# A change to a kernel

A Trainium2 kernel in raw Bass. Each change is traced through the code before it is run; then its result is given, and at the end why.

## The inputs

From the reference program:

~~~python
kernel_name = 'mk_early_fusion_d1_tok_img512_r4_22b54b'
~~~

The reference program's inputs, by name, type and shape:

~~~text
x: float32 [8, 3, 112, 112]
txt: float32 [8, 128, 128]
L0_tok_W_patch: float32 [768, 128]
L0_tok_b_patch: float32 [128]
L0_tok_pos_embed: float32 [1, 49, 128]
L0_tok_W_coord: float32 [128, 8]
L0_tok_b_coord: float32 [8]
L0_tok_W_spinor: float32 [128, 4]
L0_tok_b_spinor: float32 [4]
L0_tok_W_embed: float32 [8, 128]
L0_tok_b_embed: float32 [128]
L0_tok_ln_gamma: float32 [128]
L0_tok_ln_beta: float32 [128]
L0_tok_W_out: float32 [128, 128]
L0_tok_b_out: float32 [128]
L0_attn_W_qkv: float32 [128, 384]
L0_attn_b_qkv: float32 [384]
L0_attn_W_out: float32 [128, 128]
L0_attn_b_out: float32 [128]
L0_attn_decay_logits: float32 [8]
L0_attn_ln_g: float32 [128]
L0_attn_ln_b: float32 [128]
L0_ffn_attn_w: float32 [128, 1]
L0_ffn_attn_b: float32 [1]
L0_ffn_gate_w: float32 [128, 8]
L0_ffn_gate_b: float32 [8]
L0_ffn_w1: float32 [8, 128, 512]
L0_ffn_b1: float32 [8, 512]
L0_ffn_w2: float32 [8, 512, 128]
L0_ffn_b2: float32 [8, 128]
~~~

## The kernel

This version passes the check below. Parts that the changes do not touch are left out, as marked.

~~~python
from contextlib import ExitStack
import numpy as np
import concourse.bass as bass
from concourse import mybir
F32 = mybir.dt.float32
I32 = mybir.dt.int32
U32 = mybir.dt.uint32
ALU = mybir.AluOpType
ACT = mybir.ActivationFunctionType
AX_X = mybir.AxisListType.X
BATCH, CHANNELS, IMAGE, PATCH = 8, 3, 112, 16
GRID = IMAGE // PATCH
PATCHES = GRID * GRID
PATCH_DIM = CHANNELS * PATCH * PATCH
PATCH_CHUNKS = PATCH_DIM // 128
TEXT = 128
D = 128
COORDS, SPINOR = 8, 4
SPINOR_AT = 32
SEQ = PATCHES + TEXT
COLS = BATCH * SEQ
TOK_COLS = BATCH * PATCHES
TOK_HALF = TOK_COLS // 2
HEADS = 8
HEAD = D // HEADS
EXPERTS, HIDDEN, TOP = 8, 512, 2
HID_CHUNKS = HIDDEN // 128
EPS = 1e-5
PER = 2
GROUPS = BATCH // PER
GC = PER * SEQ
BANK = 512
LO = 128
HI = SEQ - LO
UNITS = BATCH * TOP
WARM_UPS = 10
LATE_GROUPS = (GROUPS - 2, GROUPS - 1)
TEXT_A, TEXT_B, IMG_A, IMG_B = range(4)
SET_COLS = (BATCH // 2 * TEXT, BATCH // 2 * TEXT, TOK_HALF, TOK_HALF)
SET_AT = [sum(SET_COLS[:n]) for n in range(5)]
MATS = [("center", D), ("ones_mean", D), ("coord_spinor", D), ("pos", PATCHES), ("embed", D), ("spinor_sum", D), ("tok_out", D), ("qkv", 3 * D), ("attn_out", D), ("gate", EXPERTS),
        ("bias_v", D), ("bias_gate", EXPERTS),
         ("block_ones", D), ("causal", LO), ("causal_hi", HI), ("position", SEQ),
        ("diag", BATCH * TOP), ("head_mask", HEADS)]
VECS = ["b_patch", "b_coord_spinor", "b_embed", "tok_gamma", "tok_beta", "b_tok_out", "b_q", "b_k", "b_attn_out",
        "decay", "attn_gamma", "attn_beta", "pool_w", "pool_b"]
EARLY = 6
AT = {}
for _name, _n in MATS[:EARLY] + [(_v, 1) for _v in VECS] + MATS[EARLY:]:
    AT[_name] = (sum(n for _, n in AT.values()), _n)
PARAM_COLS = sum(n for _, n in AT.values())
EARLY_COLS = AT[MATS[EARLY][0]][0]
W1_AT, W2_AT, B1_AT, B2_AT = 0, HIDDEN, 2 * HIDDEN, 2 * HIDDEN + HID_CHUNKS
EXPERT_COLS = B2_AT + 1
def build(nc, patches, text, w_patch, params, experts, out):
    ctx = ExitStack()
    with ctx:
        def sb(name, shape, dt=F32):
            return ctx.enter_context(nc.sbuf_tensor(name, shape, dt))
        def sem(name):
            return ctx.enter_context(nc.semaphore(name))
        prm = sb("prm", [128, PARAM_COLS])
        patch_in = sb("patch_in", [128, 2, PATCH_CHUNKS, TOK_HALF])
        patch_w = sb("patch_w", [128, PATCH_CHUNKS, D])
        expert_w = sb("expert_w", [128, EXPERTS, EXPERT_COLS])
        x_tok = sb("x_tok", [128, 2, TOK_HALF])
        coord_spin = sb("coord_spin", [128, 2, TOK_HALF])
# ... lines 68 to 87 left out
        decay_k = sb("decay_k", [128, SEQ])
        ones = sb("ones", [128, SEQ])
        lam = sb("lam", [128, 8])
        w_out_c = sb("w_out_c", [128, D])
        out_stat = sb("out_stat", [128, 4])
        pool_w128 = sb("pool_w128", [128, 128])
        eps_col = sb("eps_col", [128, 2])
        euler = sb("euler", [PER, EXPERTS])
        v_lo = [sb(f"v_lo{p}", [128, HEADS, 2 * HEAD]) for p in range(2)]
        v_hi = [sb(f"v_hi{p}", [128, HEADS // 2, 2 * HEAD]) for p in range(2)]
# ... lines 98 to 111 left out
        pooled = sb("pooled", [128, BATCH])
        gl = sb("gl", [PER, GROUPS, 5, EXPERTS])
        gate_idx = sb("gate_idx", [PER, GROUPS, EXPERTS], U32)
        gate_cat = sb("gate_cat", [PER, GROUPS, 2, TOP])
        gate_rows = sb("gate_rows", [PER, GROUPS, 2, PER * TOP])
        gate_all = sb("gate_all", [128, UNITS])
        expert_of = sb("expert_of", [1, UNITS], I32)
        w_fix = [q_heads[:, k, 0:EXPERT_COLS] for k in range(4)]
        hid = [q_heads[:, 4 + k, 0:HID_CHUNKS * SEQ].rearrange("p (c l) -> p c l", c=HID_CHUNKS) for k in range(2)]
        eo = [q_heads[:, 6, k * SEQ:(k + 1) * SEQ] for k in range(2)]
        acc = q_heads[:, 7, 0:SEQ]
        out_sb = rden
        ps = ctx.enter_context(nc.psum_tensor("ps", [128, 8 * BANK], F32))
        def P(name):
            at, n = AT[name]
            return prm[:, at:at + n]
        def bank(k, n=GC, rows=slice(0, 128), at=0):
            return ps[rows, k * BANK + at:k * BANK + at + n]
        def hi_rows(n):
            return slice(64 * n, 64 * n + HI)
        def gcols(t, g):
            return t[:, g * GC:(g + 1) * GC]
        def bcols(t, b):
            return t[:, b * SEQ:(b + 1) * SEQ]
        def rcols(t, b):
            return t[:, bass.ds(b * SEQ, SEQ)]
        LO_A, LO_B, TAIL, HIGH, VALUE, AV, POST_X, POST_Y = range(8)
        OUT_BANKS = (VALUE, AV)
        GATE_AT = PER * SEQ
        def post_x(g):
            return VALUE if g == GROUPS - 1 else POST_X
        def post_y(g):
            return AV if g == GROUPS - 1 else POST_Y
        SET_BANKS = ((4, 5, 5, 4), (6, 7, 7, 6), (1, 0, 0, 1), (3, 2, 2, 3))
        def set_view(t, s):
            half = s % 2
            by_batch = t[:, :].rearrange("p (b l) -> p b l", b=BATCH)[:, half * BATCH // 2:(half + 1) * BATCH // 2, :]
            return by_batch[:, :, 0:PATCHES] if s >= IMG_A else by_batch[:, :, PATCHES:SEQ]
        def shaped(flat):
            return flat.rearrange("p (b l) -> p b l", b=BATCH // 2)
        def out_place(u, k):
            if isinstance(u, int) and u < 2:
                return bank(POST_Y, SEQ, at=u * SEQ)
            return bank(OUT_BANKS[k % 2], SEQ)
        def set_bank(s, which):
            return bank(SET_BANKS[s][which], SET_COLS[s])
        def dense(t, s):
            return t[:, SET_AT[s]:SET_AT[s + 1]]
        def set_decay(t, s):
            part = t[:, 0:PATCHES] if s >= IMG_A else t[:, PATCHES:SEQ]
            return part.unsqueeze(1).to_broadcast([128, BATCH // 2, part.shape[1]])
        def tok_bank(a, which):
            return bank(2 * a + which, TOK_HALF)
        patch_w_loaded = sem("patch_w_loaded")
        early_params_loaded = sem("early_params_loaded")
        patches_loaded = [sem(f"patches_loaded{n}") for n in range(2)]
        params_loaded = sem("params_loaded")
# ... lines 169 to 211 left out
        out_var_done = sem("out_var_done")
        out_log = sem("out_log")
        out_rstd_ready = sem("out_rstd_ready")
        h1_centered = sem("h1_centered")
# ... lines 216 to 256 left out
        gate_done = sem("gate_done")
        gates_summed = sem("gates_summed")
        gate_step = [sem(f"gate_step{n}") for n in range(GROUPS)]
        gate_rows_ready = sem("gate_rows_ready")
        gate_bcast_done = sem("gate_bcast_done")
        gates_ready = sem("gates_ready")
        w_fixed = sem("w_fixed")
        block = ctx.enter_context(nc.Block())
        @block.sync
        def _(sp):
# ... lines 267 to 271 left out
            for s in (TEXT_A, TEXT_B):
                sp.wait_ge(q_dec_ready[s], 1)
                for hd in range(HEADS):
                    rows = slice(HEAD * hd, HEAD * hd + HEAD)
                    sp.dma_start(set_view(q_heads[:, hd, :], s)[rows], set_view(q_dec, s)[rows])\
                        .then_inc(q_heads_loaded[2 * s + hd // 4], 16)
                if s == TEXT_A:
                    sp.dma_start(expert_w[:], experts).then_inc(experts_loaded, 16)
            with sp.Fori(0, BATCH) as b:
                at = sp.snap(b * SEQ)
                added = sp.snap(b * TOP + TOP)
                sp.wait_ge(acc_ready, added)
                sp.dma_start(out[:, bass.ds(at, SEQ)], out_sb[:, bass.ds(at, SEQ)]).then_inc(out_stored, 16)
            sp.wait_ge(out_stored, 16 * BATCH)
        @block.gpsimd
        def _(pool):
            nc.gpsimd.memset(q_heads[:, :, :].rearrange("p h (b l) -> p (h b) l", l=SEQ)[:, :, PATCHES:SEQ], 0.0)\
                .then_inc(q_heads_zeroed, 1)
            def decay(s, what):
                if what == "q":
                    pool.wait_ge(q_elu_ready[s], 1)
                    nc.gpsimd.tensor_tensor(set_view(q_dec, s), shaped(dense(q_pos, s)), set_decay(decay_q, s),
                                            ALU.mult).then_inc(q_dec_ready[s], 1)
                else:
                    pool.wait_ge(k_elu_ready[s], 1)
                    nc.gpsimd.tensor_tensor(set_view(k_dec, s), shaped(dense(k_pos, s)), set_decay(decay_k, s),
                                            ALU.mult).then_inc(k_dec_ready[s], 1)
            def multiply_sums(g):
                pool.wait_ge(q_dec_ready[TEXT_A + g // 2], 1)
                pool.wait_ge(q_dec_ready[IMG_A + g // 2], 1)
                pool.wait_ge(k_sum_ready, PER * (g + 1))
                nc.gpsimd.tensor_tensor(gcols(qk_sum, g), gcols(q_dec, g), gcols(k_sum, g),
                                        ALU.mult).then_inc(qk_sum_ready, 1)
# ... lines 305 to 318 left out
        def _(act):
# ... lines 320 to 325 left out
            def square_of_set(s):
                act.wait_ge(ln1_centered[s], 1)
                nc.scalar.activation(dense(sq1, s), set_bank(s, 0), ACT.Square).then_inc(ln1_squared[s], 1)
            def rstd_of_set(s):
                act.wait_ge(ln1_var_done[s], 1)
                nc.scalar.activation(dense(sq1, s), set_bank(s, 1), ACT.Ln, bias=eps_col[:, 0:1])\
                    .then_inc(ln1_log[s], 1)
                act.wait_ge(ln1_log[s], 1)
                nc.scalar.activation(dense(rstd1, s), dense(sq1, s), ACT.Exp, scale=-0.5)\
                    .then_inc(ln1_rstd_ready[s], 1)
            def q_parts(s):
                act.wait_ge(q_done[s], 1)
                nc.scalar.activation(dense(q_exp, s), set_bank(s, 2), ACT.Exp, bias=P("b_q"))\
                    .then_inc(q_parts_ready[s], 1)
                nc.scalar.activation(dense(q_pos, s), set_bank(s, 2), ACT.Relu, bias=P("b_q"))\
                    .then_inc(q_parts_ready[s], 1)
            def k_parts(s):
                act.wait_ge(k_done[s], 1)
                nc.scalar.activation(dense(k_exp, s), set_bank(s, 3), ACT.Exp, bias=P("b_k"))\
                    .then_inc(k_parts_ready[s], 1)
                if s in (TEXT_B, IMG_B):
                    nc.scalar.activation(dense(k_pos, s), set_bank(s, 3), ACT.Relu, bias=P("b_k"))\
                        .then_inc(k_parts_ready[s], 1)
            def decays():
                act.wait_ge(setup_vec, 7)
                nc.scalar.activation(lam[:, 4:5], lam[:, 3:4], ACT.Ln).then_inc(setup_act, 1)
                act.wait_ge(setup_act, 2)
                nc.scalar.mul(lam[:, 5:6], lam[:, 4:5], -1.0).then_inc(setup_act, 1)
                act.wait_ge(setup_act, 3)
                act.wait_ge(params_loaded, 16)
                nc.scalar.activation(decay_q[:], P("position"), ACT.Exp, scale=lam[:, 4:5]).then_inc(decay_ready, 1)
                nc.scalar.activation(decay_k[:], P("position"), ACT.Exp, scale=lam[:, 5:6]).then_inc(decay_ready, 1)
            def spinor_square(a):
                rows = slice(SPINOR_AT, SPINOR_AT + SPINOR)
                act.wait_ge(coords_done, a + 1)
                act.wait_ge(setup_vec, 4)
                nc.scalar.activation(coord_spin[rows, a, :], bank(2 * a + 1, TOK_HALF, rows), ACT.Square,
                                     bias=P("b_coord_spinor")[rows, :]).then_inc(spinor_ready, 1)
            def manifold_bias(a):
                act.wait_ge(manifold_done, a + 1)
                nc.scalar.activation(manifold[:, a, :], tok_bank(a, 0), ACT.Identity, bias=P("b_embed"))\
                    .then_inc(manifold_ready, 1)
            def tok_square(a):
                act.wait_ge(tok_centered, a + 1)
                nc.scalar.activation(tok_sq[:, a, :], tok_bank(a, 0), ACT.Square).then_inc(tok_squared, 1)
            def tok_rstds(a):
                act.wait_ge(tok_var_done, a + 1)
                nc.scalar.activation(tok_log[:, a, :], tok_bank(a, 1), ACT.Ln, bias=eps_col[:, 0:1])\
                    .then_inc(tok_log_ready, 1)
                act.wait_ge(tok_log_ready, a + 1)
                nc.scalar.activation(tok_rstd[:, a, :], tok_log[:, a, :], ACT.Exp, scale=-0.5)\
                    .then_inc(tok_rstd_ready, 1)
# ... lines 378 to 402 left out
            def den_reciprocal(g):
                act.wait_ge(den_done, g + 1)
                nc.scalar.activation(gcols(den_log, g), bank(POST_X + g % 2), ACT.Ln, bias=eps_col[:, 1:2])\
                    .then_inc(den_log_ready, 1)
                act.wait_ge(den_log_ready, g + 1)
                nc.scalar.activation(gcols(rden, g), gcols(den_log, g), ACT.Exp, scale=-1.0)\
                    .then_inc(rden_ready, 1)
            def copy_tail(b):
                act.wait_ge(tail_done, b + 1)
                if b >= 2:
                    act.wait_ge(av_done, b - 1)
                nc.scalar.activation(s_lo[b % 2][:, :, LO:SEQ],
                                     bank(TAIL, HEADS * HI).rearrange("p (a l) -> p a l", a=HEADS),
                                     ACT.Copy).then_inc(tail_copied, 1)
            def square_out(g):
                act.wait_ge(out_done, g + 1)
                nc.scalar.activation(sq2[:, g % 2, :], bank(post_x(g)), ACT.Square, bias=out_stat[:, 3:4])\
                    .then_inc(out_squared, 1)
            def rstd_out(g):
                act.wait_ge(out_var_done, g + 1)
                nc.scalar.activation(sq2[:, g % 2, :], bank(post_y(g)), ACT.Ln, bias=eps_col[:, 0:1])\
                    .then_inc(out_log, 1)
                act.wait_ge(out_log, g + 1)
                nc.scalar.activation(rstd2[:, g % 2, :], sq2[:, g % 2, :], ACT.Exp, scale=-0.5)\
                    .then_inc(out_rstd_ready, 1)
            def square_h1(g):
                act.wait_ge(h1_centered, g + 1)
                nc.scalar.activation(sq2[:, g % 2, :], bank(post_x(g)), ACT.Square).then_inc(h1_squared, 1)
            def rstd_h1(g):
                act.wait_ge(h1_var_done, g + 1)
                nc.scalar.activation(sq2[:, g % 2, :], bank(post_y(g)), ACT.Ln, bias=eps_col[:, 0:1])\
                    .then_inc(h1_log, 1)
                act.wait_ge(h1_log, g + 1)
                nc.scalar.activation(rstd2[:, g % 2, :], sq2[:, g % 2, :], ACT.Exp, scale=-0.5)\
                    .then_inc(h1_rstd_ready, 1)
            def exp_pool(g):
                act.wait_ge(score_bias_ready, g + 1)
                for b in (PER * g, PER * g + 1):
                    nc.scalar.activation(bcols(pool_exp, b), bank(post_x(g), SEQ, at=(b % PER) * SEQ), ACT.Exp,
                                         bias=score_bias[:, b:b + 1], accum_out=exp_sum[:, b:b + 1])\
                        .then_inc(pool_exp_ready, 1)
            def gelu_hidden(u, k):
                if not isinstance(u, int) or u >= 2:
                    act.wait_ge(down_done, u - 1)
                for c in range(HID_CHUNKS):
                    if c % 2 == 0:
                        act.wait_ge(up_done, u * 2 + (c // 2 + 1))
                    nc.scalar.activation(hid[k % 2][:, c, :], bank(2 * (k % 2) + c // 2, SEQ, at=(c % 2) * SEQ),
                                         ACT.Gelu, bias=w_fix[k][:, B1_AT + c:B1_AT + c + 1]).then_inc(hid_ready, 1)
            def exp_gate(g):
                act.wait_ge(gate_shift_ready, g + 1)
                nc.scalar.activation(gl[:, g, 2, :], gl[:, g, 0, :], ACT.Exp, bias=gl[:, g, 1, 0:1],
                                     accum_out=gl[:, g, 1, 1:2]).then_inc(gate_exp_ready, 1)
# ... lines 456 to 490 left out
            def gelu_out(u, k):
                act.wait_ge(down_done, u + 1)
                if not isinstance(u, int) or u >= 2:
                    act.wait_ge(acc_ready, u - 1)
                if isinstance(u, int) and u == 0:
                    act.wait_ge(gate_logits_ready, GROUPS)
                nc.scalar.activation(eo[k % 2], out_place(u, k), ACT.Gelu,
                                     bias=w_fix[k][:, B2_AT:B2_AT + 1]).then_inc(eo_ready, 1)
# ... lines 499 to 508 left out
        def _(dve):
            dve.memset(eps_col[:, 0:1], EPS).then_inc(setup_vec, 1)
            dve.memset(eps_col[:, 1:2], 1e-6).then_inc(setup_vec, 1)
            dve.memset(ones[:], 1.0).then_inc(setup_vec, 1)
            dve.memset(coord_spin[:], 0.0).then_inc(setup_vec, 1)
            dve.memset(euler[:], float(np.e)).then_inc(v_zeroed, 1)
# ... lines 515 to 523 left out
            def projection_weights():
                dve.wait_ge(params_loaded, 16)
                dve.reduce_sum(out_stat[:, 0:1], P("attn_out"), axis=AX_X).then_inc(w_out_step, 1)
                dve.tensor_scalar(pool_w128[:], ones[:, 0:128], P("pool_w"), None, ALU.mult).then_inc(w_out_step, 1)
                dve.wait_ge(w_out_step, 2)
                dve.tensor_scalar(out_stat[:, 1:2], out_stat[:, 0:1], 1.0 / D, None, ALU.mult)\
                    .then_inc(w_out_step, 1)
                dve.wait_ge(w_out_step, 3)
                dve.tensor_scalar(w_out_c[:], P("attn_out"), out_stat[:, 1:2], None, ALU.subtract)\
                    .then_inc(w_out_step, 1)
            def projection_bias():
                dve.wait_ge(v_done, 1)
                dve.tensor_tensor(out_stat[:, 3:4], P("b_attn_out"), bank(VALUE, 1, at=2 * D), ALU.subtract)\
                    .then_inc(w_out_step, 1)
            def decay_tables():
                dve.wait_ge(decay_ready, 2)
                dve.tensor_scalar(decay_q[:], decay_q[:], float(HEAD) ** -0.5, None, ALU.mult)\
                    .then_inc(decay_ready, 1)
                dve.wait_ge(decay_ready, 3)
                dve.tensor_tensor(decay_heads[:], decay_q[:, 0:PATCHES].unsqueeze(1).to_broadcast([128, HEADS, PATCHES]),
                                  P("head_mask").unsqueeze(2).to_broadcast([128, HEADS, PATCHES]), ALU.mult)\
                    .then_inc(decay_ready, 1)
            def add_positions(a):
                dve.wait_ge(early_params_loaded, 16)
                dve.wait_ge(embed_done, a + 1)
                dve.scalar_tensor_tensor(out=shaped(x_tok[:, a, :]), in0=shaped(tok_bank(a, 0)), scalar=P("b_patch"),
                                         in1=P("pos").unsqueeze(1).to_broadcast([128, BATCH // 2, PATCHES]),
                                         op0=ALU.add, op1=ALU.add).then_inc(x_ready, 1)
            def coordinates(a):
                dve.wait_ge(coords_done, a + 1)
                dve.tensor_scalar(coord_spin[0:COORDS, a, :], bank(2 * a + 1, TOK_HALF, slice(0, COORDS)),
                                  P("b_coord_spinor")[0:COORDS, :], None, ALU.add).then_inc(coords_ready, 1)
            def enhance(a):
                dve.wait_ge(manifold_ready, a + 1)
                dve.tensor_tensor(manifold[:, a, :], manifold[:, a, :], tok_bank(a, 1), ALU.mult)\
                    .then_inc(enh_mul, 1)
                dve.wait_ge(enh_mul, a + 1)
                dve.tensor_tensor(x_enh[:, a, :], manifold[:, a, :], x_tok[:, a, :], ALU.add)\
                    .then_inc(enh_ready, 1)
            def tok_normalize(a):
                dve.wait_ge(tok_rstd_ready, a + 1)
                dve.scalar_tensor_tensor(out=tok_n[:, a, :], in0=tok_bank(a, 0), scalar=P("tok_gamma"),
                                         in1=tok_rstd[:, a, :], op0=ALU.mult, op1=ALU.mult).then_inc(tok_mul, 1)
                dve.wait_ge(tok_mul, a + 1)
                dve.tensor_scalar(tok_n[:, a, :], tok_n[:, a, :], P("tok_beta"), None, ALU.add)\
                    .then_inc(tok_normed, 1)
            def tokens_out(a):
                dve.wait_ge(tok_out_done, a + 1)
                dve.tensor_scalar(set_view(h, IMG_A + a), shaped(tok_bank(a, 0)), P("b_tok_out"), None,
                                  ALU.add).then_inc(tok_in_h, 1)
            def normalize_set(s):
                dve.wait_ge(ln1_rstd_ready[s], 1)
                dve.tensor_tensor(set_view(xn, s), shaped(set_bank(s, 0)), shaped(dense(rstd1, s)),
                                  ALU.mult).then_inc(ln1_normed[s], 1)
            def elu_q(s):
                dve.wait_ge(q_parts_ready[s], 2)
                dve.scalar_tensor_tensor(out=dense(q_pos, s), in0=dense(q_exp, s), scalar=1.0, in1=dense(q_pos, s),
                                         op0=ALU.min, op1=ALU.add).then_inc(q_elu_ready[s], 1)
            def spread_heads(s, n):
                heads = slice(4 * n, 4 * n + 4)
                by_batch = q_heads[:, heads, :].rearrange("p h (b l) -> p h b l", b=BATCH)
                half = slice((s - IMG_A) * BATCH // 2, (s - IMG_A + 1) * BATCH // 2)
                dve.wait_ge(q_elu_ready[s], 1)
                for b in range(half.start, half.stop):
                    at = (b - half.start) * PATCHES
                    dve.tensor_tensor(by_batch[:, :, b, 0:PATCHES],
                                      dense(q_pos, s)[:, at:at + PATCHES].unsqueeze(1).to_broadcast([128, 4, PATCHES]),
                                      decay_heads[:, heads, :], ALU.mult).then_inc(q_heads_spread[s - IMG_A], 1)
            def elu_k(s):
                if s in (TEXT_B, IMG_B):
                    dve.wait_ge(k_parts_ready[s], 2)
                else:
                    dve.wait_ge(k_parts_ready[s], 1)
                    dve.tensor_scalar(dense(k_pos, s), set_bank(s, 3), P("b_k"), 0.0, ALU.add, ALU.max)\
                        .then_inc(k_pos_ready[s], 1)
                    dve.wait_ge(k_pos_ready[s], 1)
                dve.scalar_tensor_tensor(out=dense(k_pos, s), in0=dense(k_exp, s), scalar=1.0, in1=dense(k_pos, s),
                                         op0=ALU.min, op1=ALU.add).then_inc(k_elu_ready[s], 1)
            def decay_queries(s):
                dve.wait_ge(q_elu_ready[s], 1)
                dve.tensor_tensor(set_view(q_dec, s), shaped(dense(q_pos, s)), set_decay(decay_q, s),
                                  ALU.mult).then_inc(q_dec_ready[s], 1)
            def decay_keys(s):
                dve.wait_ge(k_elu_ready[s], 1)
                dve.tensor_tensor(set_view(k_dec, s), shaped(dense(k_pos, s)), set_decay(decay_k, s),
                                  ALU.mult).then_inc(k_dec_ready[s], 1)
            def running_sums(a):
                dve.wait_ge(k_dec_ready[TEXT_A + a], 1)
                dve.wait_ge(k_dec_ready[IMG_A + a], 1)
                for b in range(a * BATCH // 2, (a + 1) * BATCH // 2):
                    dve.tensor_tensor_scan(bcols(k_sum, b), ones[:], bcols(k_dec, b), 0.0,
                                           ALU.mult, ALU.add).then_inc(k_sum_ready, 1)
            def add_beta(a):
                half = slice(a * COLS // 2, (a + 1) * COLS // 2)
                dve.wait_ge(text_loaded[a], 16)
                dve.wait_ge(tok_in_h, a + 1)
                dve.tensor_scalar(h_beta[:, half], h[:, half], P("attn_beta"), None, ALU.add)\
                    .then_inc(h_beta_ready, 1)
# ... lines 622 to 645 left out
            def add_value_bias(b):
                dve.wait_ge(v_done, b + 1)
                if b >= 2:
                    dve.wait_ge(av_done, b - 1)
                for rows, at, dst, first in ((slice(0, 128), 0, v_lo[b % 2], 0), (hi_rows(0), D, v_hi[b % 2], 0),
                                             (hi_rows(1), D, v_hi[b % 2], D // 2)):
                    n = dst.shape[1] * HEAD
                    halves = dst[rows, :, :].rearrange("p (j r) (a c) -> p j (r a) c", r=2, a=2)[:, :, 0:4:3, :]
                    dve.tensor_tensor(halves, bank(VALUE, n, rows, at).rearrange("p (j r c) -> p j r c", r=2, c=HEAD),
                                      P("bias_v")[rows, first:first + n].rearrange("p (j r c) -> p j r c", r=2, c=HEAD),
                                      ALU.add).then_inc(v_ready, 1)
            def mask_lo(b, n):
                dve.wait_ge(lo_done, 2 * b + n + 1)
                dve.tensor_tensor(s_lo[b % 2][:, 4 * n:4 * n + 4, 0:LO],
                                  bank(LO_A + n, 4 * LO).rearrange("p (a l) -> p a l", a=4),
                                  P("causal").unsqueeze(1).to_broadcast([128, 4, LO]),
                                  ALU.mult).then_inc(lo_masked, 1)
            def mask_high(b):
                dve.wait_ge(high_done, b + 1)
                for n in range(2):
                    rows = hi_rows(n)
                    dve.tensor_tensor(s_hi[b % 2][rows], bank(HIGH, 4 * HI, rows).rearrange("p (a l) -> p a l", a=4),
                                      P("causal_hi")[rows].unsqueeze(1).to_broadcast([HI, 4, HI]),
                                      ALU.mult).then_inc(high_masked, 1)
            def divide(b):
                dve.wait_ge(rden_ready, b // PER + 1)
                dve.wait_ge(av_done, b + 1)
                dve.tensor_tensor(bcols(att, b), bank(AV, SEQ), bcols(rden, b), ALU.mult).then_inc(att_ready, 1)
            def residual(g):
                dve.wait_ge(out_rstd_ready, g + 1)
                if g >= 2:
                    dve.wait_ge(h1_ready, g - 1)
                dve.scalar_tensor_tensor(out=attn_x[:, g % 2, :], in0=bank(post_x(g)), scalar=out_stat[:, 3:4],
                                         in1=rstd2[:, g % 2, :], op0=ALU.add, op1=ALU.mult).then_inc(out_mul, 1)
                dve.wait_ge(h_beta_ready, g // 2 + 1)
                dve.wait_ge(out_mul, g + 1)
                dve.scalar_tensor_tensor(out=gcols(h1, g), in0=attn_x[:, g % 2, :], scalar=P("attn_gamma"),
                                         in1=gcols(h_beta, g), op0=ALU.mult, op1=ALU.add).then_inc(h1_ready, 1)
            def normalize_h1(g):
                dve.wait_ge(h1_rstd_ready, g + 1)
                dve.tensor_tensor(gcols(xn3, g), bank(post_x(g)), rstd2[:, g % 2, :], ALU.mult).then_inc(h1_normed, 1)
            def score_shifts(g):
                two = slice(PER * g, PER * g + PER)
                dve.wait_ge(score_done, g + 1)
                dve.tensor_reduce(score_neg_max[:, two], bank(post_x(g)).rearrange("p (b l) -> p b l", b=PER),
                                  axis=AX_X, op=ALU.max, negate=True).then_inc(score_max_ready, 1)
                dve.wait_ge(score_max_ready, g + 1)
                dve.tensor_scalar(score_bias[:, two], score_neg_max[:, two], P("pool_b"), P("pool_b"), ALU.subtract,
                                  ALU.add).then_inc(score_bias_ready, 1)
            def pool_group(g):
                two = slice(PER * g, PER * g + PER)
                for b in (PER * g, PER * g + 1):
                    dve.wait_ge(pool_exp_ready, b + 1)
                    dve.scalar_tensor_tensor(out=bcols(pool_prod, b), in0=bcols(xn3, b), scalar=1.0,
                                             in1=bcols(pool_exp, b), op0=ALU.mult, op1=ALU.mult,
                                             accum_out=pooled_raw[:, b:b + 1]).then_inc(pooled_step, 1)
                dve.reciprocal(exp_rsum[:, two], exp_sum[:, two]).then_inc(pooled_step, 1)
                dve.wait_ge(pooled_step, 3 * (g + 1))
                dve.tensor_tensor(pooled[:, two], pooled_raw[:, two], exp_rsum[:, two], ALU.mult)\
                    .then_inc(pooled_ready, 1)
            def gate_logits(g):
                dve.wait_ge(gate_done, g + 1)
                dve.tensor_tensor(gl[:, g, 0, :], bank(POST_Y, EXPERTS, slice(0, PER), at=GATE_AT), P("bias_gate")[0:PER, :],
                                  ALU.add).then_inc(gate_logits_ready, 1)
                dve.wait_ge(gate_logits_ready, g + 1)
                dve.tensor_reduce(gl[:, g, 1, 0:1], gl[:, g, 0, :], axis=AX_X, op=ALU.max, negate=True)\
                    .then_inc(gate_shift_ready, 1)
            def gate_top(*groups):
# ... lines 714 to 730 left out
                        .then_inc(gate_step[g], 1)
                for g in groups:
                    dve.wait_ge(gate_step[g], 5)
                    dve.tensor_copy(gate_cat[:, g, 1, :], gate_idx[:, g, 0:TOP]).then_inc(gate_step[g], 1)
                    dve.reciprocal(gl[:, g, 1, 4:5], gl[:, g, 1, 3:4]).then_inc(gate_step[g], 1)
                for g in groups:
                    dve.wait_ge(gate_step[g], 7)
                    dve.tensor_scalar(gate_cat[:, g, 0, :], gl[:, g, 4, 0:TOP], gl[:, g, 1, 4:5], None, ALU.mult)\
                        .then_inc(gate_step[g], 1)
                for g in groups:
                    dve.wait_ge(gate_step[g], 8)
                    for kind in range(2):
                        dve.tensor_tensor(gate_rows[:, g, kind, :].rearrange("p (b s) -> p b s", s=TOP),
                                          P("diag")[0:PER, 0:PER * TOP].rearrange("p (b s) -> p b s", s=TOP),
                                          gate_cat[:, g, kind, :].unsqueeze(1).to_broadcast([PER, PER, TOP]),
                                          ALU.mult).then_inc(gate_rows_ready, 1)
            def shift_gates(g):
                dve.wait_ge(gate_shift_ready, g + 1)
                dve.tensor_scalar(gl[:, g, 4, :], gl[:, g, 0, :], gl[:, g, 1, 0:1], None, ALU.add)\
                    .then_inc(gates_shifted, 1)
            def sum_gates(g):
                dve.wait_ge(gate_exp_ready, g + 1)
                dve.reduce_sum(gl[:, g, 1, 1:2], gl[:, g, 2, :], axis=AX_X).then_inc(gates_summed, 1)
            def keep_gates(g):
                n = PER * TOP
                dve.wait_ge(gate_bcast_done, g + 1)
                src = POST_X if g == GROUPS - 1 else POST_Y
                dve.tensor_copy(gate_all[:, g * n:(g + 1) * n], bank(src, n, at=GATE_AT)).then_inc(gates_ready, 1)
                dve.tensor_copy(expert_of[:, g * n:(g + 1) * n], bank(src, n, slice(0, 1), at=GATE_AT + n))\
                    .then_inc(gates_ready, 1)
            dve.wait_ge(v_zeroed, 5)
            for b in range(BATCH):
                g = b // 2
                if b == 0:
                    projection_bias()
                add_value_bias(b)
                if b % 2 == 0:
                    mask_lo(b, 0)
                    if g >= 2:
                        normalize_h1(g - 2)
                    mask_lo(b, 1)
                    mask_high(b)
                    if g >= 2:
                        score_shifts(g - 2)
                    if b >= 1:
                        divide(b - 1)
                    if g >= 3:
                        gate_top(g - 3)
                else:
                    if g >= 2:
                        pool_group(g - 2)
                    mask_lo(b, 0)
                    if g >= 3:
                        keep_gates(g - 3)
                    mask_lo(b, 1)
                    if g >= 1 and b < BATCH - 1:
                        residual(g - 1)
                    mask_high(b)
                    if g >= 2:
                        gate_logits(g - 2)
                    divide(b - 1)
                    if b == BATCH - 1:
                        residual(g - 1)
                if b == 0:
                    elu_q(TEXT_B)
                    elu_k(TEXT_B)
                    elu_q(IMG_B)
                    elu_k(IMG_B)
                elif b == 1:
                    decay_keys(IMG_B)
                    running_sums(1)
                elif b == 2:
                    spread_heads(IMG_B, 0)
                    add_beta(0)
                elif b == 3:
                    spread_heads(IMG_B, 1)
                elif b == 4:
                    add_beta(1)
            last = GROUPS - 1
            def fetch(u, k):
                if not isinstance(u, int) or u >= 4:
                    dve.wait_ge(eo_ready, u - 3)
                e = dve.value_load(expert_of[0:1, bass.ds(u, 1)], min_val=0, max_val=EXPERTS - 1)
                dve.tensor_copy(w_fix[k], expert_w[:, bass.ds(e, 1), :].rearrange("p a n -> p (a n)"))\
                    .then_inc(w_fixed, 1)
            def combine(b, u):
                dve.wait_ge(eo_ready, u + 1)
                dve.scalar_tensor_tensor(out=acc, in0=eo[0], scalar=gate_all[:, bass.ds(u, 1)],
                                         in1=rcols(h1, b), op0=ALU.mult, op1=ALU.add).then_inc(acc_ready, 1)
            def combine_last(b, u):
                dve.wait_ge(acc_ready, u)
                dve.wait_ge(eo_ready, u + 1)
                dve.scalar_tensor_tensor(out=rcols(out_sb, b), in0=eo[1], scalar=gate_all[:, bass.ds(u, 1)],
                                         in1=acc, op0=ALU.mult, op1=ALU.add).then_inc(acc_ready, 1)
                dve.wait_ge(acc_ready, u + 1)
# ... lines 826 to 836 left out
            normalize_h1(last)
            keep_gates(last - 2)
            score_shifts(last)
            pool_group(last - 1)
# ... lines 841 to 855 left out
            fetch(7, 3)
            keep_gates(last - 1)
            keep_gates(last)
            dve.wait_ge(gates_ready, 2 * GROUPS)
            with dve.Fori(1, UNITS // 4 - 1) as i:
                for n in range(2):
# ... lines 862 to 870 left out
        def _(pe):
            def mm(*args, **kw):
                return nc.tensor.matmul(*args, **kw)
# ... lines 874 to 876 left out
            def keep_warm(products, at):
                for _ in range(products):
                    mm(bank(at, SEQ), ones[:, 0:128], ones[:], start=True, stop=True)
            def embed(a, first, end):
                pe.wait_ge(patches_loaded[a], 16)
                for c in range(first, end):
                    last = mm(tok_bank(a, 0), patch_w[:, c, :], patch_in[:, a, c, :], start=(c == 0),
                              stop=(c == PATCH_CHUNKS - 1))
                if end == PATCH_CHUNKS:
                    last.then_inc(embed_done, 1)
            def coordinates(a):
                pe.wait_ge(x_ready, a + 1)
                mm(tok_bank(a, 1), P("coord_spinor"), x_tok[:, a, :], start=True, stop=True)\
                    .then_inc(coords_done, 1)
            def manifolds(a):
                pe.wait_ge(coords_ready, a + 1)
                pe.wait_ge(spinor_ready, a + 1)
                mm(tok_bank(a, 0), P("embed"), coord_spin[:, a, :], start=True, stop=True)
                mm(tok_bank(a, 1), P("spinor_sum"), coord_spin[:, a, :], start=True, stop=True)\
                    .then_inc(manifold_done, 1)
            def tok_center(a):
                pe.wait_ge(enh_ready, a + 1)
                mm(tok_bank(a, 0), center, x_enh[:, a, :], start=True, stop=True).then_inc(tok_centered, 1)
            def tok_variance(a):
                pe.wait_ge(tok_squared, a + 1)
                mm(tok_bank(a, 1), mean, tok_sq[:, a, :], start=True, stop=True).then_inc(tok_var_done, 1)
            def tok_project(a):
                pe.wait_ge(tok_normed, a + 1)
                mm(tok_bank(a, 0), P("tok_out"), tok_n[:, a, :], start=True, stop=True).then_inc(tok_out_done, 1)
            def center_set(s):
                if s >= IMG_A:
                    pe.wait_ge(tok_in_h, s - IMG_A + 1)
                else:
                    pe.wait_ge(text_loaded[s], 16)
                mm(set_bank(s, 0), center, set_view(h, s), start=True, stop=True).then_inc(ln1_centered[s], 1)
            def variance_set(s):
                pe.wait_ge(ln1_squared[s], 1)
                mm(set_bank(s, 1), mean, dense(sq1, s), start=True, stop=True).then_inc(ln1_var_done[s], 1)
            def project_q(s):
                pe.wait_ge(ln1_normed[s], 1)
                mm(set_bank(s, 2), qkv[:, 0:D], set_view(xn, s), start=True, stop=True).then_inc(q_done[s], 1)
            def project_k(s):
                pe.wait_ge(ln1_normed[s], 1)
                mm(set_bank(s, 3), qkv[:, D:2 * D], set_view(xn, s), start=True, stop=True).then_inc(k_done[s], 1)
            pe.wait_ge(setup_vec, 3)
            keep_warm(WARM_UPS, POST_Y)
            pe.wait_ge(patch_w_loaded, 16)
            embed(0, 0, PATCH_CHUNKS)
# ... lines 925 to 950 left out
            def denominators(g):
                pe.wait_ge(qk_sum_ready, g + 1)
                if g >= 2:
                    pe.wait_ge(den_log_ready, g - 1)
                elif g == 0:
                    pe.wait_ge(k_parts_ready[TEXT_B], 2)
                mm(bank(POST_X + g % 2), P("block_ones"), gcols(qk_sum, g), start=True, stop=True)\
                    .then_inc(den_done, 1)
            def values(b):
                if b == 0:
                    pe.wait_ge(k_pos_ready[TEXT_A], 1)
                else:
                    pe.wait_ge(v_ready, 3 * b)
                if b == 1:
                    pe.wait_ge(w_out_step, 5)
                at = b * SEQ
                mm(bank(VALUE, D), xn[:, at:at + LO], qkv[:, 2 * D:3 * D], start=True, stop=True)
                if b == 0:
                    mm(bank(VALUE, 1, at=2 * D), mean, P("b_attn_out"), start=True, stop=True)
                for n in range(2):
                    last = mm(bank(VALUE, D // 2, hi_rows(n), at=D), xn[:, at + LO:at + SEQ],
                              qkv[:, 2 * D + n * D // 2:2 * D + (n + 1) * D // 2], start=True, stop=True)
                last.then_inc(v_done, 1)
            def scores_lo(b, n):
                at = b * SEQ
                if b % 4 == 0:
                    pe.wait_ge(q_heads_loaded[b // 4 * 2 + n], 16 * HEADS // 2)
                pe.wait_ge(q_heads_spread[b // 4], 4 * n + 4)
                pe.wait_ge(k_dec_ready[TEXT_A + b // 4], 1)
                pe.wait_ge(k_dec_ready[IMG_A + b // 4], 1)
                if b >= 1:
                    pe.wait_ge(lo_masked, 2 * b - 1 + n)
                mm(bank(LO_A + n, 4 * LO), k_dec[:, at:at + LO], q_heads[:, 4 * n:4 * n + 4, at:at + LO],
                   start=True, stop=True).then_inc(lo_done, 1)
            def scores_tail(b):
                at = b * SEQ
                if b == 0:
                    pe.wait_ge(q_parts_ready[IMG_B], 2)
                else:
                    pe.wait_ge(tail_copied, b)
                mm(bank(TAIL, HEADS * HI), k_dec[:, at:at + LO], q_heads[:, :, at + LO:at + SEQ],
                   start=True, stop=True).then_inc(tail_done, 1)
            def scores_high(b):
                at = b * SEQ
                if b == 0:
                    pe.wait_ge(k_parts_ready[IMG_B], 2)
                else:
                    pe.wait_ge(high_masked, 2 * b)
                for n in range(2):
                    last = mm(bank(HIGH, 4 * HI, hi_rows(n)), k_dec[:, at + LO:at + SEQ],
                              q_heads[:, 4 * n:4 * n + 4, at + LO:at + SEQ], start=True, stop=True)
                last.then_inc(high_done, 1)
            def attend(b):
                pe.wait_ge(v_ready, 3 * b + 3)
                pe.wait_ge(lo_masked, 2 * b + 2)
                pe.wait_ge(tail_copied, b + 1)
                pe.wait_ge(high_masked, 2 * b + 2)
                if b >= 1:
                    pe.wait_ge(att_ready, b)
                p = b % 2
                for r in range(2):
                    for j in range(HEADS // 2):
                        mm(bank(AV, SEQ, slice(32 * j, 32 * j + 32)), v_lo[p][:, 2 * j + r, :],
                           s_lo[p][:, 2 * j + r, :], start=(r == 0), stop=False)
                    for j in range(HEADS // 2):
                        rows, at_head = hi_rows(j // 2), 2 * (j % 2) + r
                        last = mm(bank(AV, HI, slice(32 * j, 32 * j + 32), at=LO), v_hi[p][rows, at_head, :],
                                  s_hi[p][rows, at_head, :], start=False, stop=(r == 1))
                last.then_inc(av_done, 1)
            def project_out(g):
                pe.wait_ge(att_ready, PER * (g + 1))
                if g == 0:
                    pe.wait_ge(den_log_ready, 3)
                elif g < GROUPS - 1:
                    pe.wait_ge(pool_exp_ready, PER * g)
                mm(bank(post_x(g)), w_out_c[:], gcols(att, g), start=True, stop=True).then_inc(out_done, 1)
            def variance_out(g):
                pe.wait_ge(out_squared, g + 1)
                if g == 0:
                    pe.wait_ge(den_log_ready, 4)
                elif g == 2:
                    pe.wait_ge(gates_ready, 2 * (g - 1))
                mm(bank(post_y(g)), mean, sq2[:, g % 2, :], start=True, stop=True).then_inc(out_var_done, 1)
            def center_h1(g):
                pe.wait_ge(h1_ready, g + 1)
                mm(bank(post_x(g)), center, gcols(h1, g), start=True, stop=True).then_inc(h1_centered, 1)
            def variance_h1(g):
                pe.wait_ge(h1_squared, g + 1)
                if 1 <= g < GROUPS - 1:
                    pe.wait_ge(gate_logits_ready, g)
                mm(bank(post_y(g)), mean, sq2[:, g % 2, :], start=True, stop=True).then_inc(h1_var_done, 1)
            def pool_scores(g):
                pe.wait_ge(h1_normed, g + 1)
                mm(bank(post_x(g)), pool_w128[:], gcols(xn3, g), start=True, stop=True).then_inc(score_done, 1)
            def gates(g):
                pe.wait_ge(pooled_ready, g + 1)
                if g < GROUPS - 2:
                    pe.wait_ge(out_log, g + 2)
                elif g == GROUPS - 2:
                    pe.wait_ge(gates_ready, 2 * g)
                else:
                    pe.wait_ge(gate_logits_ready, g)
                mm(bank(POST_Y, EXPERTS, slice(0, PER), at=GATE_AT), pooled[:, PER * g:PER * g + PER], P("gate"),
                   start=True, stop=True).then_inc(gate_done, 1)
            def spread_gates(g):
                pe.wait_ge(gate_rows_ready, 2 * (g + 1))
                if g < GROUPS - 2:
                    pe.wait_ge(h1_log, g + 2)
                elif g == GROUPS - 2:
                    pe.wait_ge(gate_logits_ready, GROUPS)
                    pe.wait_ge(eo_ready, 2)
                else:
                    pe.wait_ge(pool_exp_ready, BATCH - PER)
                mm(bank(POST_X if g == GROUPS - 1 else POST_Y, 2 * PER * TOP, at=GATE_AT), ones[0:PER, 0:128],
                   gate_rows[:, g, :, :].rearrange("p k n -> p (k n)"), start=True, stop=True).then_inc(gate_bcast_done, 1)
            for b in range(BATCH):
                g = b // 2
                values(b)
                if b % 2 == 0 and g >= 2:
                    center_h1(g - 2)
                scores_lo(b, 0)
                if b % 2 == 1 and g >= 3:
                    spread_gates(g - 3)
                if b % 2 == 1 and g >= 1:
                    project_out(g - 1)
                if b % 2 == 0 and g >= 2:
                    variance_h1(g - 2)
                if b == 0:
                    project_q(TEXT_B)
                    project_q(IMG_B)
                    project_k(IMG_B)
                    project_k(TEXT_B)
                scores_lo(b, 1)
                if b % 2 == 1 and g >= 1:
                    variance_out(g - 1)
                scores_tail(b)
                scores_high(b)
                if b % 2 == 0 and g >= 2:
                    pool_scores(g - 2)
                if b % 2 == 1 and g >= 2:
                    gates(g - 2)
                if b < 2:
                    denominators(b)
                elif b == 2:
                    denominators(2)
                    denominators(3)
                if b >= 1:
                    attend(b - 1)
            last = GROUPS - 1
            def up(u, k, b):
                pe.wait_ge(w_fixed, u + 1)
                if not isinstance(u, int) or u >= 2:
                    pe.wait_ge(hid_ready, u * 4 - 4)
                for c in range(HID_CHUNKS):
                    last = mm(bank(2 * (k % 2) + c // 2, SEQ, at=(c % 2) * SEQ),
                              w_fix[k][:, W1_AT + 128 * c:W1_AT + 128 * (c + 1)], rcols(xn3, b), start=True, stop=True)
                    if c % 2:
                        last.then_inc(up_done, 1)
            def down(u, k):
                pe.wait_ge(hid_ready, u * 4 + 4)
                if not isinstance(u, int) or u >= 4:
                    pe.wait_ge(eo_ready, u - 1)
                for c in range(HID_CHUNKS):
                    last = mm(out_place(u, k), w_fix[k][:, W2_AT + 128 * c:W2_AT + 128 * (c + 1)],
                              hid[k % 2][:, c, :], start=(c == 0), stop=(c == HID_CHUNKS - 1))
                last.then_inc(down_done, 1)
            attend(BATCH - 1)
            center_h1(last - 1)
            project_out(last)
            variance_h1(last - 1)
            variance_out(last)
            up(0, 0, 0)
            pool_scores(last - 1)
            up(1, 1, 0)
            center_h1(last)
            pe.wait_ge(h1_log, last)
            pe.wait_ge(gates_ready, 2 * (last - 2))
            down(0, 0)
            variance_h1(last)
            down(1, 1)
            spread_gates(last - 2)
            pool_scores(last)
            up(2, 2, 1)
            up(3, 3, 1)
            gates(last - 1)
            pe.wait_ge(pool_exp_ready, BATCH - PER)
            keep_warm(3, POST_X)
            gates(last)
            pe.wait_ge(pool_exp_ready, BATCH)
            pe.wait_ge(h1_log, GROUPS)
            keep_warm(4, POST_X)
            down(2, 2)
            for k in range(4):
                up(4 + k, k, 2 + k // TOP)
                down(3 + k, (k + 3) % 4)
                if k == 1:
                    spread_gates(last - 1)
                    spread_gates(last)
            with pe.Fori(2, UNITS // 4) as i:
                for k in range(4):
# ... lines 1151 to 1153 left out
def _param_array(t):
    prm = np.zeros((128, PARAM_COLS), np.float32)
    def put(name, a, row=0):
        at, n = AT[name]
        a = np.asarray(a, np.float32)
        a = a[:, None] if a.ndim == 1 else a
        prm[row:row + a.shape[0], at:at + a.shape[1]] = a
    at, _ = AT["coord_spinor"]
# ... lines 1162 to 1168 left out
    put("bias_v", np.broadcast_to(t["L0_attn_b_qkv"][2 * D:], (128, D)))
    put("bias_gate", np.broadcast_to(t["L0_ffn_gate_b"], (128, EXPERTS)))
    put("pos", t["L0_tok_pos_embed"][0].T)
    put("ones_mean", np.full((128, D), 1.0 / D))
    put("center", np.eye(D) - 1.0 / D)
    put("spinor_sum", np.ones((SPINOR, D)), SPINOR_AT)
    head_of = np.arange(D) // HEAD
    put("block_ones", head_of[:, None] == head_of[None, :])
# ... lines 1177 to 1180 left out
    put("head_mask", head_of[:, None] == np.arange(HEADS)[None, :])
    put("diag", np.repeat(np.eye(BATCH), TOP, axis=1))
    put("b_patch", t["L0_tok_b_patch"])
    put("b_coord_spinor", t["L0_tok_b_coord"])
# ... lines 1185 to 1198 left out
def kernel(**inputs):
# ... lines 1200 to 1203 left out
    arrays = {
# ... lines 1205 to 1208 left out
        "experts": np.concatenate([
            t["L0_ffn_w1"].transpose(1, 0, 2),
            t["L0_ffn_w2"].reshape(EXPERTS, HID_CHUNKS, 128, D).transpose(2, 0, 1, 3).reshape(128, EXPERTS, HIDDEN),
            t["L0_ffn_b1"].reshape(EXPERTS, HID_CHUNKS, 128).transpose(2, 0, 1),
            t["L0_ffn_b2"].T[:, :, None]], axis=2),
    }
    nc = _bacc.Bacc("TRN2", target_bir_lowering=False, num_devices=1)
    arrays = {k: np.ascontiguousarray(a) for k, a in arrays.items()}
    args = [nc.dram_tensor(k, a.shape, mybir.dt.from_np(a.dtype), kind="ExternalInput").ap()
            for k, a in arrays.items()]
    out = nc.dram_tensor("out", (D, COLS), F32, kind="ExternalOutput").ap()
# ... lines 1220 to 1223 left out
~~~

## The check

Each version is built for the chip and then run in the instruction-level simulator with its race detector on. The run must end, and the outputs must be finite and agree with the reference within bounds. A version can fail by a data race, a semaphore race, a deadlock, NaN or inf, wrong values, a read of memory that it has not written, or a refusal by the build. The simulator fills memory that was never written with NaN and refuses most reads of bytes that still belong to an earlier tile.

## Change 1, to the kernel above

~~~diff
--- before.py
+++ after.py
@@ -138,6 +138,7 @@
         LO_A, LO_B, TAIL, HIGH, VALUE, AV, POST_X, POST_Y = range(8)
         OUT_BANKS = (VALUE, AV)
         GATE_AT = PER * SEQ
+        SPREAD_AT = GATE_AT + EXPERTS
         def post_x(g):
             return VALUE if g == GROUPS - 1 else POST_X
         def post_y(g):
@@ -755,8 +756,8 @@
                 n = PER * TOP
                 dve.wait_ge(gate_bcast_done, g + 1)
                 src = POST_X if g == GROUPS - 1 else POST_Y
-                dve.tensor_copy(gate_all[:, g * n:(g + 1) * n], bank(src, n, at=GATE_AT)).then_inc(gates_ready, 1)
-                dve.tensor_copy(expert_of[:, g * n:(g + 1) * n], bank(src, n, slice(0, 1), at=GATE_AT + n))\
+                dve.tensor_copy(gate_all[:, g * n:(g + 1) * n], bank(src, n, at=SPREAD_AT)).then_inc(gates_ready, 1)
+                dve.tensor_copy(expert_of[:, g * n:(g + 1) * n], bank(src, n, slice(0, 1), at=SPREAD_AT + n))\
                     .then_inc(gates_ready, 1)
             dve.wait_ge(v_zeroed, 5)
             for b in range(BATCH):
@@ -780,14 +781,14 @@
                     if g >= 2:
                         pool_group(g - 2)
                     mask_lo(b, 0)
-                    if g >= 3:
-                        keep_gates(g - 3)
                     mask_lo(b, 1)
                     if g >= 1 and b < BATCH - 1:
                         residual(g - 1)
                     mask_high(b)
                     if g >= 2:
                         gate_logits(g - 2)
+                    if g >= 3:
+                        keep_gates(g - 3)
                     divide(b - 1)
                     if b == BATCH - 1:
                         residual(g - 1)
@@ -1028,8 +1029,6 @@
                 pe.wait_ge(out_squared, g + 1)
                 if g == 0:
                     pe.wait_ge(den_log_ready, 4)
-                elif g == 2:
-                    pe.wait_ge(gates_ready, 2 * (g - 1))
                 mm(bank(post_y(g)), mean, sq2[:, g % 2, :], start=True, stop=True).then_inc(out_var_done, 1)
             def center_h1(g):
                 pe.wait_ge(h1_ready, g + 1)
@@ -1038,6 +1037,8 @@
                 pe.wait_ge(h1_squared, g + 1)
                 if 1 <= g < GROUPS - 1:
                     pe.wait_ge(gate_logits_ready, g)
+                if g == GROUPS - 2:
+                    pe.wait_ge(gates_ready, 2)
                 mm(bank(post_y(g)), mean, sq2[:, g % 2, :], start=True, stop=True).then_inc(h1_var_done, 1)
             def pool_scores(g):
                 pe.wait_ge(h1_normed, g + 1)
@@ -1054,23 +1055,22 @@
                    start=True, stop=True).then_inc(gate_done, 1)
             def spread_gates(g):
                 pe.wait_ge(gate_rows_ready, 2 * (g + 1))
-                if g < GROUPS - 2:
+                if g == GROUPS - 3:
                     pe.wait_ge(h1_log, g + 2)
                 elif g == GROUPS - 2:
                     pe.wait_ge(gate_logits_ready, GROUPS)
                     pe.wait_ge(eo_ready, 2)
-                else:
+                elif g == GROUPS - 1:
                     pe.wait_ge(pool_exp_ready, BATCH - PER)
-                mm(bank(POST_X if g == GROUPS - 1 else POST_Y, 2 * PER * TOP, at=GATE_AT), ones[0:PER, 0:128],
+                mm(bank(POST_X if g == GROUPS - 1 else POST_Y, 2 * PER * TOP, at=SPREAD_AT), ones[0:PER, 0:128],
                    gate_rows[:, g, :, :].rearrange("p k n -> p (k n)"), start=True, stop=True).then_inc(gate_bcast_done, 1)
+            last = GROUPS - 1
             for b in range(BATCH):
                 g = b // 2
                 values(b)
                 if b % 2 == 0 and g >= 2:
                     center_h1(g - 2)
                 scores_lo(b, 0)
-                if b % 2 == 1 and g >= 3:
-                    spread_gates(g - 3)
                 if b % 2 == 1 and g >= 1:
                     project_out(g - 1)
                 if b % 2 == 0 and g >= 2:
@@ -1087,6 +1087,9 @@
                 scores_high(b)
                 if b % 2 == 0 and g >= 2:
                     pool_scores(g - 2)
+                if b == BATCH - 1:
+                    pe.wait_ge(out_log, last)
+                    spread_gates(last - 3)
                 if b % 2 == 1 and g >= 2:
                     gates(g - 2)
                 if b < 2:
@@ -1096,7 +1099,6 @@
                     denominators(3)
                 if b >= 1:
                     attend(b - 1)
-            last = GROUPS - 1
             def up(u, k, b):
                 pe.wait_ge(w_fixed, u + 1)
                 if not isinstance(u, int) or u >= 2:
~~~

### Trace

**1. The hunks, in order.**
- a: new constant `SPREAD_AT = GATE_AT + EXPERTS`.
- b: `keep_gates` reads PSUM at `SPREAD_AT` and `SPREAD_AT + n`, in `POST_Y`, or in `POST_X` for group 3.
- c: on DVE, `keep_gates(g - 3)` moves from between the two `mask_lo` to after `gate_logits(g - 2)`.
- d: `variance_out(2)` loses `pe.wait_ge(gates_ready, 2)`.
- e: `variance_h1(2)` gains `pe.wait_ge(gates_ready, 2)`.
- f: `spread_gates` keeps its `h1_log` wait only for g = 1, so g = 0 has only `gate_rows_ready`; its output moves to `SPREAD_AT`.
- g: `last = GROUPS - 1` moves above the PE loop.
- h: `spread_gates(0)` leaves its place after `scores_lo(7, 0)` and goes after `scores_high(7)`, behind `out_log >= 3` and ahead of `gates(1)`.

**2. Sizes and names.** GRID is 7 and PATCHES 49, so SEQ = 177, GC = 354 and GATE_AT = 354. SPREAD_AT = 362. The gate matmul fills columns 354..361; the spread fills 2·2·2 = 8 columns, 362..369. `keep_gates` has n = 4 and reads 362..365 and 366..369. All stay below 512, within one bank. Both sides use the new name, so for every g the read columns are the written ones, and g = 3 picks `POST_X` on both sides. `SPREAD_AT` is defined in `build` before use. `last` is set before the loop uses it; the `last = mm(...)` lines inside helpers are local. The operands remain TensorE writes and VectorE reads of fp32 PSUM, as the Trainium skill's PSUM page allows.

**3. PE order at the moved place.** For b = 7 (g = 3) PE now issues: `values(7)`, `scores_lo(7,0)`, `project_out(2)`, `scores_lo(7,1)`, `variance_out(2)`, `scores_tail(7)`, `scores_high(7)`, wait `out_log >= 3`, `spread_gates(0)`, `gates(1)`, `attend(6)`. Afterwards come `attend(7)`, `center_h1(2)`, `project_out(3)`, `variance_h1(2)`.

**4. Does `variance_out(2)` overwrite bank 7 under a reader, now that its wait is gone?** It writes columns 0..353. Earlier readers of bank 7 are `rstd_h1(1)` on ACT and `gate_logits(0)` on DVE. `variance_h1(1)`, at b = 6, waited `gate_logits_ready >= 1`, so the second is finished. For the first, `project_out(2)` waits `pool_exp_ready >= 4`; `exp_pool(1)` follows `score_bias_ready >= 2`, which follows `pool_scores(1)`, which waits `h1_normed >= 2`, which follows `h1_rstd_ready >= 2`, raised after the Ln that read the bank. `keep_gates(0)` cannot be reading yet, because its spread is issued later. The removed wait has no object at this point.

**5. Does `spread_gates(0)` collide with ACT or DVE in bank 7?** The Trainium skill's PSUM page says bank and quadrant, not address, decide a collision, so disjoint columns alone would not close this. The last ACT read of bank 7 is `rstd_out(2)`'s Ln, whose completion makes `out_log` 3, and `pe.wait_ge(out_log, last)` is that wait. DVE's `gate_logits(0)` was covered in step 4. The dropped `h1_log >= 2` is implied by step 4's chain. Its operand `gate_rows[:, 0]` is covered by `gate_rows_ready >= 2`, two increments from group 0.

**6. `gates(1)` directly follows the spread in the same bank: can `keep_gates(0)` read while it writes?** The spread raises `gate_bcast_done` to 1, so the wait inside `keep_gates(0)` alone would let DVE read during `gates(1)`. DVE's new order is `mask_high(7)`, `gate_logits(1)`, `keep_gates(0)`. `gate_logits(1)` first does `dve.wait_ge(gate_done, 2)`, which is completion of `gates(1)`. Thus both reads come after both matmuls; matmuls complete in program order by the skill's TensorE page. With the old column base, `gates(1)` would have overwritten the spread values; with 362 it writes 354..361 only. Its `start=True` clears bits, not data. Hunks a, c and h fit together.

**7. The next PE write to bank 7.** `variance_out(3)` goes to AV. `variance_h1(2)` waits `gate_logits_ready >= 2` and now `gates_ready >= 2`. `keep_gates(0)` increments `gates_ready` twice and nothing earlier increments it in the printed order, so 2 means both reads ended. The condition `1 <= g < GROUPS - 1` includes g = 2. Covered.

**8. Is there a cycle?** DVE at b = 7 waits `gate_done >= 2` in `gate_logits(1)`. PE needs `pooled_ready >= 2` (from `pool_group(1)`, earlier on DVE), `high_masked >= 14` (from b = 6), `lo_masked >= 13` and 14 (from b = 6), `gate_rows_ready >= 2` (from `gate_top(0)` at b = 6), and `out_log >= 3` (from `variance_out(2)`, earlier on PE). `gates(1)` already demanded `out_log >= 3` at this same point, so ACT's order, partly left out, meets no new demand there. `mask_high(7)` needs `scores_high(7)`, issued before the spread. `divide(6)` needs `attend(6)`, after `gates(1)`, which does not need it. `variance_h1(2)` needs `gates_ready >= 2`, reached on DVE before `divide(6)`, while PE comes to it only after `attend(7)`. No cycle.

**9. Later spreads.** g = 1 keeps `h1_log >= 3` and follows `down(1,1)`. Is ACT reading `down`'s output in bank 7? `gelu_out(0)` waits `gate_logits_ready >= 4`, which needs `gates(3)`, issued later. `keep_gates(1)` is finished before `gates(2)`, which waits `gates_ready >= 4`. g = 2 waits `gate_logits_ready >= 4` and `eo_ready >= 2`, so both gelu reads of bank 7 are done. g = 3 writes bank 6, after `pool_exp_ready >= 8` was waited for. Only columns change for these.

**10. Did the removed wait carry another order?** Formerly `gates_ready >= 2` flowed through `variance_out(2)` to `residual(2)`, ahead of any `fetch` reading `expert_of`. Now `residual(2)` waits `out_mul >= 3`, an increment by a DVE instruction behind `keep_gates(0)`; the skill's PSUM page gives VectorE a strict FIFO queue. The first `fetch` has no wait of its own (`eo_ready` is waited for only from `u >= 4`) and comes after the loop, behind this wait, so this decides nothing against the change here. `down(0,0)` still waits `gates_ready >= 2`, already met by then.

**11. Weighing.** No semaphore gains a new incrementing engine, and counts are unchanged. The riskiest access is `keep_gates(0)` in bank 7 beside `gates(1)`, closed by `dve.wait_ge(gate_done, g + 1)` in the preceding `gate_logits(1)`; the following overwrite is closed by the new `gates_ready` wait in `variance_h1(2)`. The forecast is a pass, with small doubt left in unprinted ACT and DVE lines.

Verdict before the run: it passes the check (chance of passing: 90 in 100).

### Result

The version passed the check.

## Why change 1 passed

A near version failed with a data race:

~~~text
PsumBankConflict: PSUM bank conflict (core 0): DVE READ(ps) and the earlier PE WRITE(ps) both use PSUM bank 7, partitions 0-31, and nothing orders them: the earlier instruction is PE instruction #230 and engine DVE is only synchronized with PE instructions through #229.
Prior Instruction I-1600 :  PE Matmult wait:S[out_log]>=3 out=[dt.float32@ps_set+3938:[[4096, 2], [1, 8]]] in=[dt.float32@prm_set+1343:[[1993, 128], [1, 8]], dt.float32@pooled_set+2:[[8, 128], [1, 2]]] start_tensor_calc=True stop_tensor_calc=True tile_size=(128, 32) tile_position=(0, 0)  update:S[gate_done]++1
[cut]
~~~

From that version to this one:

~~~diff
--- before.py
+++ after.py
@@ -782,6 +782,4 @@
                         pool_group(g - 2)
                     mask_lo(b, 0)
-                    if g >= 3:
-                        keep_gates(g - 3)
                     mask_lo(b, 1)
                     if g >= 1 and b < BATCH - 1:
@@ -790,4 +788,6 @@
                     if g >= 2:
                         gate_logits(g - 2)
+                    if g >= 3:
+                        keep_gates(g - 3)
                     divide(b - 1)
                     if b == BATCH - 1:
~~~

`spread_gates(0)` and `gates(1)` are now adjacent PE writes to bank 7 (`POST_Y`), at columns 362..369 and 354..361. Separate columns keep the spread values, but the Trainium skill's PSUM page makes bank and quadrant the collision unit, and the message applies that rule too. `keep_gates(0)` must therefore not read until both matmuls are complete.

Its own wait, `dve.wait_ge(gate_done...)` being absent there, is `dve.wait_ge(gate_bcast_done, g + 1)`, which the spread alone meets. The order comes from the instruction ahead on DVE: `gate_logits(1)` does `dve.wait_ge(gate_done, g + 1)`, raised by `gates(1)`.

The near version kept `keep_gates(g - 3)` between the two `mask_lo` calls, before that wait. Its message names a PE matmul at `ps_set+3938`, which is 7 × 512 + 354, with `wait:S[out_log]>=3` and an update of `gate_done`: this is `gates(1)`, #230. DVE was ordered only through #229, likely the spread. Moving the call below `gate_logits(g - 2)` removes the race.

In the original kernel, `variance_out(2)` waited `gates_ready` 2 before `gates(1)`, which protected the early read. Here the following overwrite, `variance_h1(2)`, has `pe.wait_ge(gates_ready, 2)` instead.

The trace in hindsight. The forecast was right. Step 6 decided it: it asked whether `keep_gates(0)` could read during `gates(1)` and closed that with the `gate_done` wait in `gate_logits(1)`, the very order the near version lacked. Step 7 closed the next overwrite. Step 10 closed the order to `fetch` with `residual(2)`'s wait `out_mul >= 3`, an increment by a DVE instruction behind `keep_gates(0)`; a strict FIFO queue without that wait orders issue and does not by itself make a same-engine write visible. The pass settles the doubt over unprinted ACT and DVE lines for the simulator only; on a chip it is not run.

To carry over. When two PE writes to one PSUM bank and quadrant become adjacent, and the second does not wait for the reader of the first, check that this reader also waits for the second, even where their columns differ. When a wait that held back the second write is removed, look for the reader's wait that replaces it.
